# A change to a kernel

A Trainium2 kernel in raw Bass. Each change is traced through the code before it is run; then its result is given, and at the end why.

## The inputs

From the reference program:

~~~python
kernel_name = 'mk_perceiver_d1_seqx_r8_d2a0ea'
~~~

The reference program's inputs, by name, type and shape:

~~~text
x: float32 [128, 32, 128]
ctx_768: float32 [128, 257, 96]
L0_xattn_Wq: float32 [128, 1024]
L0_xattn_Wk: float32 [96, 1024]
L0_xattn_Wv: float32 [96, 1024]
L0_xattn_Wo: float32 [1024, 128]
L0_xattn_bo: float32 [128]
L0_attn_mix_k: float32 [1, 1, 128]
L0_attn_mix_v: float32 [1, 1, 128]
L0_attn_mix_r: float32 [1, 1, 128]
L0_attn_W_key: float32 [128, 128]
L0_attn_W_value: float32 [128, 128]
L0_attn_W_receptance: float32 [128, 128]
L0_attn_W_output: float32 [128, 128]
L0_attn_time_decay: float32 [16]
L0_attn_time_first: float32 [16]
L0_ffn_Wr: float32 [8, 128]
L0_ffn_br: float32 [8]
L0_ffn_W1: float32 [8, 512, 128]
L0_ffn_b1: float32 [8, 512]
L0_ffn_W2: float32 [8, 128, 512]
L0_ffn_b2: float32 [8, 128]
~~~

## The kernel

This version passes the check below. Parts that the changes do not touch are left out, as marked.

~~~python
from contextlib import ExitStack
import concourse.bass as bass
from concourse import mybir
ALU = mybir.AluOpType
ACT = mybir.ActivationFunctionType
# ... lines 6 to 11 stand in the diff
def wait(eng, sem, value):
    if isinstance(value, int) and value <= 0:
        return
    eng.wait_ge(sem, value)
class Chain:
    def __init__(self, eng, sem):
        self.eng, self.sem, self.base, self.count = eng, sem, 0, 0
    def at(self, base):
        self.base, self.count = base, 0
    def link(self, ins):
        self.count += 1
        ins.then_inc(self.sem, 1)
        self.eng.wait_ge(self.sem, self.base + self.count)
    def mark(self, ins):
        self.count += 1
        ins.then_inc(self.sem, 1)
def perceiver_layer_kernel(nc, x, ctx, Wq, Wk, Wv, Wo, bo, mix_k, mix_v, mix_r, W_key, W_value,
                           W_rec, W_out, decay, first, Wr, br, W1, b1, W2, b2, out):
    B, N, C = x.shape
    _, M, CC = ctx.shape
    HD = Wq.shape[1]
    H = 16
    D = HD // H
    SCALE = float(D) ** -0.5
    TOK = B * N
    G = TOK // P
    GB = P // N
# ... lines 39 to 44 left out
    CH = 8
    CT = G // CH
    SEQ = CT * GB
    T = CT * P
    E = Wr.shape[0]
    FF = W1.shape[1]
    FC = FF // P
# ... lines 52 to 57 stand in the diff
    def sem(name):
# ... lines 59 to 65 stand in the diff
        stats = sb("stats", [P, G, 6])
        mean = sb("mean", [P, G])
        std = sb("std", [P, G])
        rst = sb("rst", [P, G])
        tmpv = sb("tmpv", [P, G])
        varp = sb("varp", [P, G])
        xn = sb("xn", [P, 2, CT, C])
# ... lines 73 to 79 left out
        s_out = sem("s_out")
# ... lines 81 to 125 left out
        s_tab = sem("s_tab")
        s_texp = sem("s_texp")
        s_tdve = sem("s_tdve")
        s_ln2 = sem("s_ln2")
# ... lines 130 to 139 stand in the diff
            return arena.enter_context(nc.sbuf_tensor(name, shape, dt))
        x1h = asb("x1h", [P, TOK], F16)
        x1l = asb("x1l", [P, TOK], F16)
        bob = asb("bob", [P, C])
        Ahi = asb("Ahi", [P, H, CC], F16)
        Alo = asb("Alo", [P, H, CC], F16)
        Bhi = asb("Bhi", [CC, H, C], F16)
        Blo = asb("Blo", [CC, H, C], F16)
        raw = asb("raw", [P, NP2, GB, MC + 1, CC])
# ... lines 149 to 175 left out
        wqT = warena.enter_context(nc.sbuf_tensor("wqT", [P, H // 2, P], F32))
        wkT = warena.enter_context(nc.sbuf_tensor("wkT", [P, H // 2, CC], F32))
        wvT = warena.enter_context(nc.sbuf_tensor("wvT", [P, H // 2, CC], F32))
# ... lines 179 to 181 left out
        def lsb(name, shape, dt=F32):
            return late.enter_context(nc.sbuf_tensor(name, shape, dt))
# ... lines 184 to 200 left out
        dmx = lsb("dmx", [P, T])
        ekv = lsb("ekv", [P, T])
        fab = lsb("fab", [P, 2, T])
        cs = lsb("cs", [P, 2, SEQ, N + 1])
        sraw = lsb("sraw", [P, 2, T])
        scl = lsb("scl", [P, 2, T])
        sst = lsb("sst", [P, 2, T])
        num = lsb("num", [P, T])
# ... lines 209 to 238 stand in the diff
            return buf[:, :, :].rearrange("p (q two) c -> p two q c", two=2)[:, k % 2, 4 * (k // 2):4 * (k // 2) + 4, :]
        def where(it, j):
            return 8 * it + j, 2 * it + j // GB, j % GB, (j // GB) % NP2
        def pe_ctxT(n, s8, s4):
# ... lines 243 to 245 left out
            for half, src in enumerate((chi, clo)):
# ... lines 247 to 284 left out
        def pe_y(g, gp):
            wait(nc.tensor, s_Ol, GB * (g + 1))
# ... lines 287 to 298 left out
        def exists(n, last=B):
            return not isinstance(n, int) or 0 <= n < last
# ... lines 301 to 333 left out
        def act_step(it, j):
            n, g, jj, gp = where(it, j)
            if exists(n - 1):
                wait(nc.scalar, s_PV, n - 2)
                for c in range(MC):
                    wait(nc.scalar, s_T, MC * (n - 1) + c + 1)
                    nc.scalar.activation(Th[:, n_par(j - 1), c, :], bank[4 + c][:, :], ACT.Copy).then_inc(s_Th, 1)
            for t in range(QT):
                if exists(n + 1):
# ... lines 343 to 345 left out
                    nc.scalar.activation(Pe[:, n_par(j + 1), t, :], bank[SB[t]][:, 0:M], ACT.Exp,
                                         bias=nmax[:, n_par(j + 1), t:t + 1],
# ... lines 348 to 350 left out
            if exists(n - 1):
# ... lines 352 to 354 left out
                nc.scalar.activation(Oh[:, ((j - 1) // GB) % NP2, :, ((j - 1) % GB) * N:((j - 1) % GB + 1) * N],
                                     bank[6][0:CC, :].rearrange("p (h t) -> p h t", h=H), ACT.Copy).then_inc(s_Oh, 1)
        def q_view(buf, par, c):
            return buf[:, par, :, c * P:(c + 1) * P].rearrange("p b (h t) -> p h b t", h=QT)
        def act_q(k, par, c):
            wait(nc.scalar, s_q, k + 1)
            wait(nc.scalar, s_S, QT * (k - c) - QT * GB)
            nc.scalar.activation(q_view(qh, par, c), bank[3][0:CC, :].rearrange("p (h b t) -> p h b t", h=QT, b=GB),
                                 ACT.Copy).then_inc(s_qh, 1)
        def dve_q(k, par, c):
            wait(nc.vector, s_qh, k + 1)
            nc.vector.tensor_tensor(q_view(ql, par, c), bank[3][0:CC, :].rearrange("p (h b t) -> p h b t", h=QT, b=GB),
                                    q_view(qh, par, c), ALU.subtract).then_inc(s_ql, 1)
        def dve_step(it, j):
# ... lines 369 to 371 left out
            for kind, t in (("max", 0), ("max", 1), ("low", 0), ("max", 2), ("low", 1), ("max", 3)):
                if kind == "low" and exists(n - 1):
                    wait(nc.vector, s_Th, MC * (n - 1) + t + 1)
                    nc.vector.tensor_tensor(Tl[:, n_par(j - 1), t, :], bank[4 + t][:, :], Th[:, n_par(j - 1), t, :],
                                            ALU.subtract).then_inc(s_Tl, 1)
# ... lines 377 to 390 left out
            if exists(n - 1):
                wait(nc.vector, s_Oh, n)
                sl = (slice(None), ((j - 1) // GB) % NP2, slice(None), slice(((j - 1) % GB) * N, ((j - 1) % GB + 1) * N))
                nc.vector.tensor_tensor(Ol[sl], bank[6][0:CC, :].rearrange("p (h t) -> p h t", h=H), Oh[sl],
                                        ALU.subtract).then_inc(s_Ol, 1)
            if jj == 1 and exists(g - 1, G):
                wait(nc.vector, s_y, g)
                tile = X[:, bass.ds(g - 1, 1), :].rearrange("p o c -> p (o c)")
                nc.vector.tensor_tensor(tile, tile, bank[3][:, 0:C], ALU.add).then_inc(s_res, 1)
# ... lines 400 to 411 left out
        def pool_step(it, j):
            n, g, jj, gp = where(it, j)
            if exists(n + 1):
# ... lines 415 to 423 left out
                nc.gpsimd.tensor_tensor(e12[:, par, 0:R3:2, :], lastcol.unsqueeze(1).broadcast_to([P, 2, QT]),
                                        one[:, 0:1].unsqueeze(2).broadcast_to([P, 2, QT]), ALU.mult).then_inc(s_ehi, 1)
                wait(nc.gpsimd, s_ehi, n + 2)
                nc.gpsimd.tensor_tensor(e12[:, par, 1, :], lastcol, e12[:, par, 0, :], ALU.subtract).then_inc(s_elo, 1)
            if exists(n + 4):
                if (j + 4) % GB == 0:
                    wait(nc.gpsimd, s_ctx[((j + 4) // GB) % NP2], 32 * (it + 1 + ((j + 4) // GB - ((j + 4) // GB) % NP2) // NP2))
                pool_prep(n + 4, (j + 4) % NC8, ((j + 4) // GB) % NP2, (j + 4) % GB)
        def pipeline(eng, step):
            for j in range(-1, 7):
                step(0, j)
            with eng.Fori(1, B // 8 - 1) as it:
                for j in range(-1, 7):
                    step(it, j)
            for j in range(-1, 10):
                step(B // 8 - 1, j)
        def over_chunks(eng):
            def run(body):
                body(0)
# ... lines 443 to 448 stand in the diff
            def _(i):
                for t in range(CT):
                    nc.vector.bn_stats(stats[:, bass.ds(CT * i + t, 1), :].rearrange("p o s -> p (o s)"),
                                       X[:, bass.ds(CT * i + t, 1), :].rearrange("p o c -> p (o c)"))\
                        .then_inc(chain.sem, 1)
            chain.at(base + G)
            nc.vector.wait_ge(chain.sem, base + G)
            chain.mark(nc.vector.tensor_tensor(tmpv[:, :], stats[:, :, 1], stats[:, :, 4], ALU.add))
# ... lines 457 to 461 left out
        def dve_rstd(chain, phase):
            nc.vector.tensor_tensor(varp[:, :], varp[:, :], tmpv[:, :], ALU.add).then_inc(s_var, 1)
# ... lines 464 to 485 left out
        def _(sp):
            sp.dma_start(X[:, :, :], xt_dram).then_inc(s_x, 16)
            sp.dma_start(wq_r[:, :], Wq).then_inc(s_w, 16)
            sp.dma_start(wk_r[:, :], Wk).then_inc(s_w, 16)
            sp.dma_start(wv_r[:, :], Wv).then_inc(s_w, 16)
            sp.dma_start(wo_r[:, :, :], Wo.rearrange("(a p) c -> p a c", p=P)).then_inc(s_w, 16)
            sp.dma_start(bob[:, :], bo.rearrange("(o c) -> o c", o=1).broadcast_to([P, C])).then_inc(s_bo, 16)
            sp.dma_start(c256[:, :], ctx[:, LAST, :]).then_inc(s_c256, 16)
            sp.wait_ge(s_raw0, 2)
            def load_ctx(g, par):
                b0 = GB * g
                wait(sp, s_clo, GB * (g - 1))
                sp.dma_start(raw[:, par, :, 0:MC, :], ctx_main[:, bass.ds(b0, GB), :, :]).then_inc(s_ctx[par], 16)
                sp.dma_start(raw[0:1, par, :, MC, :], ctx[bass.ds(b0, GB), LAST:M, :].rearrange("b o c -> o b c"))\
                    .then_inc(s_ctx[par], 16)
            def load_z(g, par):
                wait(sp, s_PV, GB * (g - 1))
                for t in range(QT):
                    sp.dma_start(Z[t:LR:QT, par, :, t, :], zdram[:, bass.ds(GB * g, GB), :]).then_inc(s_z[par], 16)
            load_ctx(0, 0)
            load_ctx(1, 1)
            sp.wait_ge(s_ch, 2)
            for r, part in enumerate((c256h, c256h, c256l)):
                sp.dma_start(zdram[r], part[:, :]).then_inc(s_zd, 16)
            sp.wait_ge(s_zd, 16 * R3)
# ... lines 511 to 516 left out
            sp.wait_ge(s_res, G)
            for i, w in enumerate((W_key, W_value, W_rec, W_out)):
                sp.dma_start(w2r[:, i, :], w).then_inc(s_w2, 16)
            for i, m in enumerate((mix_k, mix_v, mix_r)):
                sp.dma_start(mix[:, i:i + 1], col(m)).then_inc(s_w2, 16)
# ... lines 522 to 541 stand in the diff
            nc.gpsimd.memset(one[:, :], 1.0).then_inc(s_id, 1)
            nc.gpsimd.memset(raw[:, :, :, MC, :], 0.0).then_inc(s_raw0, 1)
            nc.gpsimd.memset(Z[:, :, :, :, :], 0.0).then_inc(s_raw0, 1)
            pool.wait_ge(s_id, 2)
            nc.gpsimd.affine_select(out=identf[:, :], in_=identf[:, :], compare_op=ALU.not_equal, fill=1.0,
                                    base=0, pattern=[[-1, P]], channel_multiplier=1).then_inc(s_const, 1)
            pool.wait_ge(s_const, 1)
            nc.gpsimd.tensor_copy(ident[:, :], identf[:, :]).then_inc(s_const, 1)
# ... lines 550 to 553 left out
            nc.gpsimd.tensor_tensor(c256l[:, :], c256[:, :], c256h[:, :], ALU.subtract).then_inc(s_ch, 1)
# ... lines 555 to 558 left out
            pool.wait_ge(s_xn1, CH)
            nc.gpsimd.tensor_tensor(X[:, :, :], X[:, :, :], bob[:, :].unsqueeze(1).broadcast_to([P, G, C]), ALU.add)\
                .then_inc(s_bo, 1)
            pipeline(nc.gpsimd, pool_step)
            pool.wait_ge(s_res, G)
            nc.gpsimd.iota(tt[:, :], pattern=[[1, N + 1]], base=0, channel_multiplier=0,
                           allow_small_or_imprecise_dtypes=True).then_inc(s_tab, 1)
            nc.gpsimd.iota(desc[:, :], pattern=[[-1, E]], base=E, channel_multiplier=0,
# ... lines 567 to 582 stand in the diff
                pool.wait_ge(s_m["xc"], i + 1)
                for k in range(3):
                    last = nc.gpsimd.tensor_tensor(tmp3[:, k, :].rearrange("p (s n) -> p s n", n=N), xT33[:, :, 0:N],
                                                   omm[:, k:k + 1].unsqueeze(2).broadcast_to([P, SEQ, N]), ALU.mult)
                last.then_inc(s_m["tmp"], 1)
                for k in range(2):
                    pool.wait_ge(s_m["cs"], 2 * i + k + 1)
# ... lines 590 to 595 stand in the diff
            for k in range(6):
                act.wait_ge(s_wT, k + 1)
                dst, w = ((wqT, P), (wkT, CC), (wvT, CC))[k // 2]
                nc.scalar.activation(dst[:, 4 * (k % 2):4 * (k % 2) + 4, :],
                                     bank[k % 2][:, 0:4 * w].rearrange("p (a c) -> p a c", a=4), ACT.Copy)\
                    .then_inc(s_wTc, 1)
            for k in range(8):
# ... lines 603 to 607 left out
                else:
                    nc.scalar.activation(heads(Bhi, k - 4),
                                         bank[2 + k % 2][0:CC, :].rearrange("p (a c) -> p a c", a=4), ACT.Copy)\
                        .then_inc(s_abh, 1)
            @over_chunks(act)
            def _(i):
                act.wait_ge(s_x1T, i + 1)
                nc.scalar.activation(x1h[:, bass.ds(T * i, T)], bank[4][:, :], ACT.Copy).then_inc(s_x1h, 1)
            for c in range(QT):
# ... lines 617 to 622 stand in the diff
            nc.scalar.activation(nlw[:, :], dcy[:, :], ACT.Exp).then_inc(s_texp, 1)
            act.wait_ge(s_tdve, 1)
            act.wait_ge(s_tab, 1)
            nc.scalar.activation(apw[:, :], tt[:, :], ACT.Exp, scale=nlw2[:, 0:1])\
                .then_inc(s_texp, 1)
            @over_chunks(act)
            def _(i):
                act.wait_ge(s_m["xT"], i + 1)
                wait(act, s_m["mix"], i)
                nc.scalar.activation(xT33[:, :, 1:N + 1], bank[0][:, :].rearrange("p (s n) -> p s n", n=N), ACT.Copy)\
                    .then_inc(s_m["xc"], 1)
                act.wait_ge(s_m["kvr"], 3 * i + 1)
                wait(act, s_m["res"], i)
# ... lines 636 to 664 stand in the diff
            pe.wait_ge(s_w, 16 * 4)
            for k in range(6):
                src, w = ((wq_r, P), (wk_r, CC), (wv_r, CC))[k // 2]
                wait(pe, s_wTc, k - 1)
                for a in range(4):
                    p = 4 * (k % 2) + a
                    last = nc.tensor.transpose(bank[k % 2][:, a * w:(a + 1) * w], src[:, p * P:(p + 1) * P],
                                               identf[0:w, 0:w])
                last.then_inc(s_wT, 1)
            pe.wait_ge(s_wTc, 6)
            for k in range(8):
                wait(pe, s_abl, k - 1)
                for a in range(4):
                    lo, pair = (k % 2) * D, (k % 4) // 2 * 4 + a
# ... lines 679 to 690 left out
            pe.wait_ge(s_x1l, CH)
            pe.wait_ge(s_abl, 8)
            pe_ctxT(0, 0, 0)
            for c in range(QT):
                pe_q(c, c, slice(0, P))
            pe.wait_ge(s_ql, QT)
            pipeline(nc.tensor, pe_step)
            pe.wait_ge(s_res, G)
            pe.wait_ge(s_w2, 16 * (7 + 2 * HS))
# ... lines 700 to 707 stand in the diff
                pe_norm_T(0, 0, s_m["xT"])
                for k in range(3):
                    pe.wait_ge(s_m["mix"], i + 1)
                    nc.tensor.matmul(bank[1 + k][:, :], w2T[:, k, :], xm3[:, k, :], start=True, stop=True)\
                        .then_inc(s_m["kvr"], 1)
                pe.wait_ge(s_m["ek"], i + 1)
                nc.tensor.matmul(bank[4][:, :], blk[:, :], ek[:, :], start=True, stop=True).then_inc(s_m["sum"], 1)
                pe.wait_ge(s_m["o"], i + 1)
                for t in range(CT):
# ... lines 717 to 765 stand in the diff
            dve.wait_ge(s_x, 16)
            dve_stats(chain, 0)
            dve_rstd(chain, 1)
            for k in range(8):
                dve.wait_ge(s_abh, k + 1)
                if k < 4:
                    nc.vector.scalar_tensor_tensor(heads(Alo, k), bank[2 + k % 2][:, 0:4 * CC].rearrange("p (a c) -> p a c", a=4),
                                                   SCALE, heads(Ahi, k), ALU.mult, ALU.subtract).then_inc(s_abl, 1)
                else:
                    nc.vector.tensor_tensor(heads(Blo, k - 4), bank[2 + k % 2][0:CC, :].rearrange("p (a c) -> p a c", a=4),
                                            heads(Bhi, k - 4), ALU.subtract).then_inc(s_abl, 1)
            @over_chunks(dve)
            def _(i):
# ... lines 779 to 781 left out
                nc.vector.tensor_tensor(x1l[:, bass.ds(T * i, T)], bank[4][:, :], x1h[:, bass.ds(T * i, T)],
                                        ALU.subtract).then_inc(s_x1l, 1)
# ... lines 784 to 788 left out
            dve.wait_ge(s_res, G)
            base = LS
            dve_stats(chain, base)
            dve_rstd(chain, 2)
            dve.wait_ge(s_w2, 16 * (7 + 2 * HS))
            chain.link(nc.vector.tensor_scalar(omm[:, :], mix[:, :], -1.0, 1.0, ALU.mult, ALU.add))
            dve.wait_ge(s_texp, 1)
# ... lines 796 to 802 stand in the diff
            def _(i):
                m.at(per * i)
                dve_norm(i, 0, s_m["xn"])
                dve.wait_ge(s_m["tmp"], i + 1)
                for k in range(3):
                    last = nc.vector.scalar_tensor_tensor(xm3[:, k, :].rearrange("p (s n) -> p s n", n=N),
# ... lines 809 to 811 left out
                last.then_inc(s_m["mix"], 1)
                v3 = lambda a: a.rearrange("p (s n) -> p s n", n=N)
                inv = iap[:, 1:N + 1].unsqueeze(1).broadcast_to([P, SEQ, N])
                dve.wait_ge(s_m["ek"], i + 1)
                dve.wait_ge(s_m["kvr"], 3 * i + 2)
                m.link(nc.vector.tensor_tensor(ekv[:, :], ek[:, :], bank[2][:, :], ALU.mult))
                m.mark(nc.vector.tensor_tensor(v3(fab[:, 0, :]), v3(ekv[:, :]), inv, ALU.mult))
                dve.wait_ge(s_m["sum"], i + 1)
                m.link(nc.vector.tensor_tensor(v3(fab[:, 1, :]), v3(bank[4][:, :]), inv, ALU.mult))
                wait(dve, s_m["st"], 2 * i)
                for k in range(2):
# ... lines 823 to 825 left out
                    last.then_inc(s_m["cs"], 1)
                for k in range(2):
                    dve.wait_ge(s_m["st"], 2 * i + k + 1)
                    m.link(nc.vector.tensor_scalar(scl[:, k, :], sraw[:, k, :], -FMAX, FMAX, ALU.max, ALU.min))
                    m.link(nc.vector.scalar_tensor_tensor(sst[:, k, :], sraw[:, k, :], FMAX, scl[:, k, :],
                                                          ALU.is_le, ALU.mult))
                m.mark(nc.vector.scalar_tensor_tensor(num[:, :], ekv[:, :], nlw[:, 1:2], sst[:, 0, :], ALU.mult, ALU.add))
                m.link(nc.vector.scalar_tensor_tensor(den[:, :], bank[4][:, :], nlw[:, 1:2], sst[:, 1, :],
                                                      ALU.mult, ALU.add))
                m.link(nc.vector.tensor_scalar(dmx[:, :], den[:, :], 1e-6, None, ALU.max))
                dve.wait_ge(s_m["er"], i + 1)
                m.link(nc.vector.scalar_tensor_tensor(rec[:, :], er[:, :], 1.0, dmx[:, :], ALU.add, ALU.mult))
                m.link(nc.vector.reciprocal(den[:, :], rec[:, :]))
# ... lines 839 to 876 stand in the diff
        'L0_ffn_Wr', 'L0_ffn_br', 'L0_ffn_W1', 'L0_ffn_b1', 'L0_ffn_W2', 'L0_ffn_b2']
_OUTS = [((128, 32, 128), 'float32')]
def kernel(**inputs):
    import numpy as _np
# ... lines 881 to 895 left out
~~~

## The check

Each version is built for the chip and then run in the instruction-level simulator with its race detector on. The run must end, and the outputs must be finite and agree with the reference within bounds. A version can fail by a data race, a semaphore race, a deadlock, NaN or inf, wrong values, a read of memory that it has not written, or a refusal by the build. The simulator fills memory that was never written with NaN and refuses most reads of bytes that still belong to an earlier tile.

## Change 1, to the kernel above

~~~diff
--- before.py
+++ after.py
@@ -6,6 +6,8 @@
 AX = mybir.AxisListType
 F32 = mybir.dt.float32
 F16 = mybir.dt.float16
+I32 = mybir.dt.int32
+U32 = mybir.dt.uint32
 P = 128
 EPS = 1e-5
 FMAX = 3.4028234663852886e38
@@ -52,6 +54,10 @@
     HS = C // H
     R3 = 3
     LR = R3 * QT
+    RW = C + 3
+    NT = G + E
+    UN = 4
+    FAR = 1 << 20
     top = ExitStack()
     def sb(name, shape, dt=F32):
         return top.enter_context(nc.sbuf_tensor(name, shape, dt))
@@ -59,7 +65,8 @@
         return top.enter_context(nc.semaphore(name))
     with top:
         bank = [top.enter_context(nc.psum_tensor(f"bank{i}", [P, 512], F32)) for i in range(8)]
-        X = sb("X", [P, G, C])
+        R = sb("R", [P, G, RW])
+        X = R[:, :, 0:C]
         identf = sb("identf", [P, P])
         one = sb("one", [P, 1])
         ident = sb("ident", [P, P], F16)
@@ -130,10 +137,26 @@
         s_m = {n: sem("m_" + n) for n in ("xn", "xT", "xc", "tmp", "mix", "kvr", "ek", "er", "er1", "sum",
                                           "cs", "st", "o", "y", "res", "ch")}
         s_w3 = sem("s_w3")
-        s_w3e = [sem(f"s_w3e{i}") for i in range(2)]
+        s_w3r = sem("s_w3r")
         s_w3T = sem("s_w3T")
-        s_w3Tc = sem("s_w3Tc")
-        s_f = {n: sem("f_" + n) for n in ("xn", "xT", "xc", "lg", "h", "hr", "y", "acc", "ch", "eq")}
+        s_w3h = sem("s_w3h")
+        s_w3l = sem("s_w3l")
+        s_small = sem("s_small")
+        s_smallT = sem("s_smallT")
+        s_ftab = sem("s_ftab")
+        s_fill = sem("s_fill")
+        s_row = sem("s_row")
+        s_hot = sem("s_hot")
+        s_cnt = sem("s_cnt")
+        s_pos = sem("s_pos")
+        s_te = sem("s_te")
+        s_sorted = sem("s_sorted")
+        s_route = sem("s_route")
+        s_ysum = sem("s_ysum")
+        s_f = {n: sem("f_" + n) for n in ("xn", "xT", "xc", "lg", "rt")}
+        s_xs = [sem(f"s_xs{u}") for u in range(4)]
+        s_store = [sem(f"s_store{u}") for u in range(4)]
+        s_t = {n: sem("t_" + n) for n in ("xn", "xT", "xh", "xl", "h", "hr", "hh", "hl", "y", "sum", "out")}
         block = top.enter_context(nc.Block())
         arena = ExitStack()
         def asb(name, shape, dt=F32):
@@ -209,30 +232,61 @@
         den = lsb("den", [P, T])
         rec = lsb("rec", [P, T])
         oT = lsb("oT", [P, T])
-        w1r = lsb("w1r", [P, 2, FC, C])
-        w2fr = lsb("w2fr", [P, 2, FF])
-        W1T = lsb("W1T", [P, E, FF])
-        W2T = lsb("W2T", [P, E, FC, C])
+        w1r = lsb("w1r", [P, FC, C])
+        w2fr = lsb("w2fr", [P, FF])
+        W1h = lsb("W1h", [P, E, FF], F16)
+        W1l = lsb("W1l", [P, E, FF], F16)
+        W2h = lsb("W2h", [P, E, FF], F16)
+        W2l = lsb("W2l", [P, E, FF], F16)
         wrr = lsb("wrr", [E, C])
         wrT = lsb("wrT", [P, E])
         brb = lsb("brb", [P, E])
         b1r = lsb("b1r", [E * FC, P])
         b1T = lsb("b1T", [P, E * FC])
-        b2r = lsb("b2r", [1, E * C])
-        ones1 = lsb("ones1", [1, P])
+        b2b = lsb("b2b", [P, E, C])
         desc = lsb("desc", [P, E])
+        tri = lsb("tri", [P, P], F16)
+        onesh = lsb("onesh", [P, P], F16)
+        onesr = lsb("onesr", [P, G])
+        kk = lsb("kk", [P, E, G])
+        ti = lsb("ti", [P, NT, E])
+        fill = lsb("fill", [P, RW])
         x3T = lsb("x3T", [P, T])
-        lg = lsb("lg", [P, CT, E])
-        eq = lsb("eq", [P, CT, E])
-        wt = lsb("wt", [P, CT, E])
-        mx = lsb("mx", [P, CT])
-        hb = lsb("hb", [P, 2, FC, T])
+        lg = lsb("lg", [P, G, E])
+        eq = lsb("eq", [P, G, E])
+        wt = lsb("wt", [P, G, E])
+        hot = lsb("hot", [P, G, E], F16)
+        mx = lsb("mx", [P, G])
+        cnt = lsb("cnt", [P, G, E])
+        run = lsb("run", [P, G, E])
+        before = lsb("before", [P, G, E])
+        slot = lsb("slot", [P, G, E])
+        gt = lsb("gt", [P, E, G])
+        tiles = lsb("tiles", [P, E])
+        ends = lsb("ends", [P, E])
+        offs = lsb("offs", [P, E])
+        ge = lsb("ge", [P, NT, E])
+        te = lsb("te", [P, NT])
+        tei = lsb("tei", [P, NT], I32)
+        posf = lsb("posf", [P, G])
+        pos = lsb("pos", [P, G], U32)
+        xs = lsb("xs", [P, UN, RW])
+        xsn = lsb("xsn", [P, 2, C])
+        xsh = lsb("xsh", [P, 2, P], F16)
+        xsl = lsb("xsl", [P, 2, P], F16)
+        hr = lsb("hr", [P, 2, FC, P])
+        hh = lsb("hh", [P, 2, FC, P], F16)
+        hl = lsb("hl", [P, 2, FC, P], F16)
+        ysum = lsb("ysum", [P, 2, C])
+        yout = lsb("yout", [P, UN, C])
+        idx = lsb("idx", [P, UN], U32)
         late.close()
         bankh = [b[:, :].bitcast(F16) for b in bank]
         zdram = nc.dram_tensor("last_rows", [R3, B, CC], F16, kind="Internal").ap()
         SB = (0, 1, 2, 0)
         xt_dram = x.rearrange("(g b) n c -> (b n) g c", b=GB)
-        out_dram = out.rearrange("(g b) n c -> (b n) g c", b=GB)
+        out_rows = out.rearrange("b n c -> (b n) c")
+        sorted_rows = nc.dram_tensor("sorted_rows", [NT * P, RW], F32, kind="Internal").ap()
         ctx_main = ctx[:, 0:MC * P, :].rearrange("b (p s) c -> p b s c", s=MC)
         col = lambda a: a.rearrange("a b c -> c (a b)")
         def heads(buf, k):
@@ -443,6 +497,14 @@
                 with eng.Fori(1, CH) as i:
                     body(i)
             return run
+        def over_tiles(eng, step):
+            for u in range(-1, 2 * UN - 1):
+                step(0, u)
+            with eng.Fori(2, NT // UN) as it:
+                for u in range(-1, UN - 1):
+                    step(it, u)
+            for u in range(UN - 1, UN + 2):
+                step(NT // UN - 1, u)
         LS = G + 6 + 5
         def dve_stats(chain, base):
             @over_chunks(nc.vector)
@@ -522,20 +584,29 @@
             for i, v in enumerate((decay, first)):
                 for a in range(HS):
                     sp.dma_start(dcy[a:P:HS, i:i + 1], v.rearrange("(h o) -> h o", o=1)).then_inc(s_w2, 16)
-            sp.dma_start(wrr[:, :], Wr).then_inc(s_w3, 16)
+            sp.dma_start(wrr[:, :], Wr).then_inc(s_small, 16)
+            sp.dma_start(b1r[:, :], b1.rearrange("e (f p) -> (e f) p", p=P)).then_inc(s_small, 16)
             sp.dma_start(brb[:, :], br.rearrange("(o e) -> o e", o=1).broadcast_to([P, E])).then_inc(s_w3, 16)
-            sp.dma_start(b1r[:, :], b1.rearrange("e (f p) -> (e f) p", p=P)).then_inc(s_w3, 16)
-            sp.dma_start(b2r[:, :], b2.rearrange("(o e) d -> o (e d)", o=1)).then_inc(s_w3, 16)
-            for e in range(E):
-                if e >= 2:
-                    sp.wait_ge(s_w3T, 1 + 2 * (e - 1))
-                sp.dma_start(w1r[:, e % 2, :, :], W1[e].rearrange("(f p) d -> p f d", p=P)).then_inc(s_w3e[e % 2], 16)
-                sp.dma_start(w2fr[:, e % 2, :], W2[e]).then_inc(s_w3e[e % 2], 16)
+            sp.dma_start(b2b[:, :, :], b2.rearrange("(o e) d -> o e d", o=1).broadcast_to([P, E, C])).then_inc(s_w3, 16)
+            sp.wait_ge(s_ftab, 7)
+            sp.dma_start(sorted_rows.rearrange("(t p) c -> p t c", p=P),
+                         fill[:, :].unsqueeze(1).broadcast_to([P, NT, RW])).then_inc(s_fill, 16)
             @over_chunks(sp)
             def _(i):
-                sp.wait_ge(s_f["acc"], E * (i + 1))
-                sp.dma_start(out_dram[:, bass.ds(CT * i, CT), :], X[:, bass.ds(CT * i, CT), :]).then_inc(s_out, 16)
-            sp.wait_ge(s_out, 16 * CH)
+                wait(sp, s_w3T, 2 * i)
+                sp.dma_start(w1r[:, :, :], W1[bass.ds(i, 1)].rearrange("e (f p) d -> p (e f) d", p=P)).then_inc(s_w3r, 16)
+                sp.dma_start(w2fr[:, :], W2[bass.ds(i, 1)].rearrange("e d f -> d (e f)")).then_inc(s_w3r, 16)
+            sp.wait_ge(s_sorted, 16 * G)
+            def load_tile(s, u):
+                wait(sp, s_t["sum"], s - UN + 1)
+                sp.dma_start(xs[:, u, :], sorted_rows[bass.ds(P * s, P), :]).then_inc(s_xs[u], 16)
+            for u in range(UN):
+                load_tile(u, u)
+            with sp.Fori(1, NT // UN) as i:
+                for u in range(UN):
+                    load_tile(UN * i + u, u)
+            for u in range(UN):
+                sp.wait_ge(s_store[u], 16 * (NT // UN))
         @block.gpsimd
         def _(pool):
             nc.gpsimd.memset(identf[:, :], 0.0).then_inc(s_id, 1)
@@ -567,16 +638,30 @@
                            allow_small_or_imprecise_dtypes=True).then_inc(s_tab, 1)
             nc.gpsimd.memset(xT33[:, :, :], 0.0).then_inc(s_tab, 1)
             nc.gpsimd.memset(cs[:, :, :, :], 0.0).then_inc(s_tab, 1)
-            nc.gpsimd.memset(ones1[:, :], 1.0).then_inc(s_tab, 1)
             nc.gpsimd.memset(onesn[:, :], 1.0).then_inc(s_tab, 1)
             nc.gpsimd.memset(blk[:, :], 1.0).then_inc(s_tab, 1)
-            pool.wait_ge(s_tab, 7)
+            pool.wait_ge(s_tab, 6)
             bv = blk[:, :].rearrange("p (h a) -> p h a", a=HS)
             nc.gpsimd.affine_select(out=bv, in_=bv, compare_op=ALU.is_ge, fill=0.0, base=0,
                                     pattern=[[-HS, H], [0, HS]], channel_multiplier=1).then_inc(s_tab, 1)
-            pool.wait_ge(s_tab, 8)
+            pool.wait_ge(s_tab, 7)
             nc.gpsimd.affine_select(out=bv, in_=bv, compare_op=ALU.is_ge, fill=0.0, base=HS - 1,
                                     pattern=[[HS, H], [0, HS]], channel_multiplier=-1).then_inc(s_tab, 1)
+            nc.gpsimd.memset(tri[:, :], 1.0).then_inc(s_ftab, 1)
+            nc.gpsimd.memset(onesh[:, :], 1.0).then_inc(s_ftab, 1)
+            nc.gpsimd.memset(onesr[:, :], 1.0).then_inc(s_ftab, 1)
+            nc.gpsimd.memset(fill[:, 0:RW - 1], 0.0).then_inc(s_ftab, 1)
+            nc.gpsimd.iota(kk[:, :, :], pattern=[[0, E], [P, G]], base=0, channel_multiplier=0,
+                           allow_small_or_imprecise_dtypes=True).then_inc(s_ftab, 1)
+            nc.gpsimd.iota(ti[:, :, :], pattern=[[1, NT], [0, E]], base=0, channel_multiplier=0,
+                           allow_small_or_imprecise_dtypes=True).then_inc(s_ftab, 1)
+            nc.gpsimd.iota(fill[:, RW - 1:RW], pattern=[[1, 1]], base=FAR, channel_multiplier=1,
+                           allow_small_or_imprecise_dtypes=True).then_inc(s_ftab, 1)
+            nc.gpsimd.iota(R[:, :, RW - 1], pattern=[[P, G]], base=0, channel_multiplier=1,
+                           allow_small_or_imprecise_dtypes=True).then_inc(s_ftab, 1)
+            pool.wait_ge(s_ftab, 8)
+            nc.gpsimd.affine_select(out=tri[:, :], in_=tri[:, :], compare_op=ALU.is_gt, fill=0.0, base=0,
+                                    pattern=[[1, P]], channel_multiplier=-1).then_inc(s_ftab, 1)
             @over_chunks(nc.gpsimd)
             def _(i):
                 pool.wait_ge(s_tdve, 1)
@@ -590,6 +675,26 @@
                     nc.gpsimd.tensor_tensor(sraw[:, k, :].rearrange("p (s n) -> p s n", n=N), cs[:, k, :, 0:N],
                                             apw[:, 0:N].unsqueeze(1).broadcast_to([P, SEQ, N]), ALU.mult)\
                         .then_inc(s_m["st"], 1)
+            pool.wait_ge(s_fill, 16)
+            pool.wait_ge(s_row, 2)
+            pool.wait_ge(s_pos, 1)
+            for g in range(G):
+                nc.gpsimd.indirect_dma_start(sorted_rows, bass.IndirectOffsetOnAxis(ap=pos[:, g:g + 1], axis=0),
+                                             R[:, g, :], None, bounds_check=NT * P - 1).then_inc(s_sorted, 16)
+            def pool_tile(it, u):
+                s = UN * it + u
+                wait(pool, s_t["out"], min(s - 1, NT) if isinstance(s, int) else s - 1)
+                if exists(s, NT):
+                    wait(pool, s_t["y"], s - 1)
+                    wait(pool, s_t["hh"], s + 1)
+                    nc.gpsimd.tensor_tensor(hl[:, u % 2, :, :], hr[:, u % 2, :, :], hh[:, u % 2, :, :], ALU.subtract)\
+                        .then_inc(s_t["hl"], 1)
+                if exists(s - 2, NT):
+                    v = (u - 2) % UN
+                    nc.gpsimd.indirect_dma_start(out_rows, bass.IndirectOffsetOnAxis(ap=idx[:, v:v + 1], axis=0),
+                                                 yout[:, v, :], None, bounds_check=TOK - 1, oob_is_err=False)\
+                        .then_inc(s_store[v], 16)
+            over_tiles(pool, pool_tile)
         @block.scalar
         def _(act):
             act_std(1)
@@ -617,6 +722,9 @@
                 act_q(c, 0, c)
             pipeline(nc.scalar, act_step)
             act_std(2)
+            act.wait_ge(s_smallT, 1)
+            nc.scalar.activation(wrT[:, :], bank[0][:, 0:E], ACT.Copy).then_inc(s_smallT, 1)
+            nc.scalar.activation(b1T[:, :], bank[0][:, E:E + E * FC], ACT.Copy).then_inc(s_smallT, 1)
             act.wait_ge(s_w2T, 1)
             nc.scalar.activation(w2T[:, :, :].rearrange("p a c -> p (a c)"), bank[1][:, :], ACT.Copy).then_inc(s_w2Tc, 1)
             act.wait_ge(s_w2, 16 * (7 + 2 * HS))
@@ -636,29 +744,34 @@
                 nc.scalar.activation(ek[:, :], bank[1][:, :], ACT.Exp).then_inc(s_m["ek"], 1)
                 act.wait_ge(s_m["kvr"], 3 * i + 3)
                 nc.scalar.activation(er[:, :], bank[3][:, :], ACT.Exp, scale=-1.0).then_inc(s_m["er"], 1)
+                for k, dst in enumerate((W1h, W2h)):
+                    act.wait_ge(s_w3T, 2 * i + k + 1)
+                    nc.scalar.activation(dst[:, bass.ds(i, 1), :].rearrange("p o f -> p (o f)"), bank[6 + k][:, :],
+                                         ACT.Copy).then_inc(s_w3h, 1)
             act_std(3)
-            act.wait_ge(s_w3T, 1)
-            nc.scalar.activation(wrT[:, :], bank[0][:, 0:E], ACT.Copy).then_inc(s_w3Tc, 1)
-            nc.scalar.activation(b1T[:, :], bank[0][:, E:E + E * FC], ACT.Copy).then_inc(s_w3Tc, 1)
-            for e in range(E):
-                act.wait_ge(s_w3T, 2 + 2 * e)
-                nc.scalar.activation(W1T[:, e, :], bank[1][:, :], ACT.Copy).then_inc(s_w3Tc, 1)
-                act.wait_ge(s_w3T, 3 + 2 * e)
-                nc.scalar.activation(W2T[:, e, :, :].rearrange("p f c -> p (f c)"), bank[2][:, :], ACT.Copy)\
-                    .then_inc(s_w3Tc, 1)
-            act.wait_ge(s_w3Tc, 2 + 2 * E)
             @over_chunks(act)
             def _(i):
                 act.wait_ge(s_f["xT"], i + 1)
-                wait(act, s_f["y"], E * i)
+                wait(act, s_f["rt"], i)
                 nc.scalar.activation(x3T[:, :], bank[0][:, :], ACT.Copy).then_inc(s_f["xc"], 1)
-                for e in range(E):
-                    if e >= 2:
-                        act.wait_ge(s_f["y"], E * i + e - 1)
+            act.wait_ge(s_te, 1)
+            act.wait_ge(s_f["lg"], CH)
+            def act_tile(it, u):
+                s = UN * it + u
+                if exists(s, NT):
+                    e = act.value_load(tei[0:1, bass.ds(s, 1)], min_val=0, max_val=E - 1)
+                    wait(act, s_t["h"], s + 1)
+                    wait(act, s_t["hl"], s - 1)
+                    act.wait_ge(s_smallT, 3)
                     for f in range(FC):
-                        act.wait_ge(s_f["h"], E * FC * i + FC * e + f + 1)
-                        nc.scalar.activation(hb[:, e % 2, f, :], bank[2 + f][:, :], ACT.Relu,
-                                             bias=b1T[:, FC * e + f:FC * e + f + 1]).then_inc(s_f["hr"], 1)
+                        last = nc.scalar.activation(hr[:, u % 2, f, :], bank[2 + u % 2][:, f * P:(f + 1) * P], ACT.Relu,
+                                                    bias=b1T[:, bass.ds(FC * e + f, 1)])
+                    last.then_inc(s_t["hr"], 1)
+                if exists(s + 1, NT):
+                    wait(act, s_t["xT"], s + 2)
+                    wait(act, s_t["h"], s)
+                    nc.scalar.activation(xsh[:, (u + 1) % 2, :], bank[(u + 1) % 2][:, 0:P], ACT.Copy).then_inc(s_t["xh"], 1)
+            over_tiles(act, act_tile)
         @block.tensor
         def _(pe):
             pe.wait_ge(s_const, 2)
@@ -700,8 +813,12 @@
             for a in range(4):
                 last = nc.tensor.transpose(bank[1][:, a * P:(a + 1) * P], w2r[:, a, :], identf[:, :])
             last.then_inc(s_w2T, 1)
+            pe.wait_ge(s_small, 32)
+            nc.tensor.transpose(bank[0][:, 0:E], wrr[:, :], identf[0:E, 0:E])
+            nc.tensor.transpose(bank[0][:, E:E + E * FC], b1r[:, :], identf[0:E * FC, 0:E * FC]).then_inc(s_smallT, 1)
             pe.wait_ge(s_w2Tc, 1)
-            pe.wait_ge(s_tab, 9)
+            pe.wait_ge(s_smallT, 3)
+            pe.wait_ge(s_tab, 8)
             @over_chunks(pe)
             def _(i):
                 pe.wait_ge(s_m["xn"], i + 1)
@@ -717,49 +834,63 @@
                     last = nc.tensor.matmul(bank[5][:, t * P:(t + 1) * P], oT[:, t * P:(t + 1) * P], w2T[:, 3, :],
                                             start=True, stop=True)
                 last.then_inc(s_m["y"], 1)
-            pe.wait_ge(s_w3, 16 * 4)
-            pe.wait_ge(s_m["res"], CH)
-            nc.tensor.transpose(bank[0][:, 0:E], wrr[:, :], identf[0:E, 0:E])
-            nc.tensor.transpose(bank[0][:, E:E + E * FC], b1r[:, :], identf[0:E * FC, 0:E * FC]).then_inc(s_w3T, 1)
-            for e in range(E):
-                pe.wait_ge(s_w3e[e % 2], 32 * (e // 2 + 1))
-                wait(pe, s_w3Tc, 2 + 2 * e if e else 0)
+                pe.wait_ge(s_w3r, 32 * (i + 1))
+                wait(pe, s_w3l, 2 * i)
                 for f in range(FC):
-                    last = nc.tensor.transpose(bank[1][:, f * P:(f + 1) * P], w1r[:, e % 2, f, :], identf[:, :])
+                    last = nc.tensor.transpose(bank[6][:, f * P:(f + 1) * P],
+                                               w1r[:, f, :], identf[:, :])
                 last.then_inc(s_w3T, 1)
                 for f in range(FC):
-                    last = nc.tensor.transpose(bank[2][:, f * P:(f + 1) * P], w2fr[:, e % 2, f * P:(f + 1) * P],
+                    last = nc.tensor.transpose(bank[7][:, f * P:(f + 1) * P],
+                                               w2fr[:, f * P:(f + 1) * P],
                                                identf[:, :])
                 last.then_inc(s_w3T, 1)
-            pe.wait_ge(s_w3Tc, 2 + 2 * E)
             @over_chunks(pe)
             def _(i):
                 pe.wait_ge(s_f["xn"], i + 1)
                 pe_norm_T(0, 0, s_f["xT"])
                 pe.wait_ge(s_f["xc"], i + 1)
+                wait(pe, s_f["lg"], i)
                 for t in range(CT):
                     last = nc.tensor.matmul(bank[1][:, t * E:(t + 1) * E], x3T[:, t * P:(t + 1) * P], wrT[:, :],
                                             start=True, stop=True)
-                last.then_inc(s_f["lg"], 1)
-                for e in range(E + 1):
-                    if e < E:
-                        for f in range(FC):
-                            if e:
-                                pe.wait_ge(s_f["hr"], E * FC * i + FC * (e - 1) + f + 1)
-                            nc.tensor.matmul(bank[2 + f][:, :], W1T[:, e, f * P:(f + 1) * P], x3T[:, :],
-                                             start=True, stop=True).then_inc(s_f["h"], 1)
-                    if e:
-                        y = e - 1
-                        pe.wait_ge(s_f["hr"], E * FC * i + FC * e)
-                        if y >= 2:
-                            pe.wait_ge(s_f["acc"], E * i + y - 1)
-                        for t in range(CT):
-                            o = bank[6 + y % 2][:, t * P:(t + 1) * P]
-                            for f in range(FC):
-                                nc.tensor.matmul(o, hb[:, y % 2, f, t * P:(t + 1) * P], W2T[:, y, f, :],
-                                                 start=(f == 0), stop=False)
-                            last = nc.tensor.matmul(o, ones1[:, :], b2r[:, y * C:(y + 1) * C], start=False, stop=True)
-                        last.then_inc(s_f["y"], 1)
+                last.then_inc(s_f["rt"], 1)
+            pe.wait_ge(s_hot, 1)
+            for k, m in enumerate((tri, onesh)):
+                nc.tensor.matmul(bank[2 + k][:, 0:G * E], m[:, :], hot[:, :, :].rearrange("p g e -> p (g e)"),
+                                 start=True, stop=True).then_inc(s_cnt, 1)
+            pe.wait_ge(s_te, 1)
+            def pe_tile(it, u):
+                s = UN * it + u
+                if exists(s, NT):
+                    e = pe.value_load(tei[0:1, bass.ds(s, 1)], min_val=0, max_val=E - 1)
+                    wait(pe, s_t["xl"], s + 1)
+                    wait(pe, s_t["hr"], s - 1)
+                    pe.wait_ge(s_w3l, 2 * E)
+                    for f in range(FC):
+                        for k, (w, a) in enumerate(((W1h, xsh), (W1h, xsl), (W1l, xsh))):
+                            last = nc.tensor.matmul(bank[2 + u % 2][:, f * P:(f + 1) * P],
+                                                    w[:, bass.ds(e, 1), f * P:(f + 1) * P].rearrange("p o c -> p (o c)"),
+                                                    a[:, u % 2, :], start=(k == 0), stop=(k == 2))
+                    last.then_inc(s_t["h"], 1)
+                if exists(s + 1, NT):
+                    v = (u + 1) % 2
+                    wait(pe, s_t["xn"], s + 2)
+                    wait(pe, s_t["xl"], s)
+                    nc.tensor.transpose(bank[v][:, 0:P], xsn[:, v, :], identf[:, :]).then_inc(s_t["xT"], 1)
+                if exists(s - 1, NT):
+                    v = (u - 1) % 2
+                    e = pe.value_load(tei[0:1, bass.ds(s - 1, 1)], min_val=0, max_val=E - 1)
+                    wait(pe, s_t["hl"], s)
+                    wait(pe, s_t["sum"], s - 2)
+                    pe.wait_ge(s_w3l, 2 * E)
+                    for f in range(FC):
+                        for k, (a, w) in enumerate(((hh, W2h), (hh, W2l), (hl, W2h))):
+                            last = nc.tensor.matmul(bank[4 + v][:, 0:C], a[:, v, f, :],
+                                                    w[:, bass.ds(e, 1), f * P:(f + 1) * P].rearrange("p o c -> p (o c)"),
+                                                    start=(f == 0 and k == 0), stop=(f == FC - 1 and k == 2))
+                    last.then_inc(s_t["y"], 1)
+            over_tiles(pe, pe_tile)
         @block.vector
         def _(dve):
             chain = Chain(dve, s_ln)
@@ -796,7 +927,7 @@
             nc.vector.tensor_scalar(nlw2[:, :], nlw[:, :], -1.0, None, ALU.mult).then_inc(s_tdve, 1)
             dve.wait_ge(s_texp, 2)
             chain.link(nc.vector.reciprocal(iap[:, :], apw[:, :]))
-            dve.wait_ge(s_tab, 9)
+            dve.wait_ge(s_tab, 8)
             m = Chain(dve, s_m["ch"])
             per = 12
             @over_chunks(dve)
@@ -839,38 +970,95 @@
                 nc.vector.tensor_tensor(oT[:, :], num[:, :], den[:, :], ALU.mult).then_inc(s_m["o"], 1)
                 assert m.count == per
                 dve.wait_ge(s_m["y"], i + 1)
-                xc = X[:, bass.ds(CT * i, CT), :].rearrange("p t c -> p (t c)")
-                nc.vector.tensor_tensor(xc, xc, bank[5][:, :], ALU.add).then_inc(s_m["res"], 1)
+                xc = X[:, bass.ds(CT * i, CT), :]
+                nc.vector.tensor_tensor(xc, xc, bank[5][:, :].rearrange("p (t c) -> p t c", t=CT), ALU.add)\
+                    .then_inc(s_m["res"], 1)
+                for k, (hi, lo) in enumerate(((W1h, W1l), (W2h, W2l))):
+                    dve.wait_ge(s_w3h, 2 * i + k + 1)
+                    e = (slice(None), bass.ds(i, 1), slice(None))
+                    nc.vector.tensor_tensor(lo[e].rearrange("p o f -> p (o f)"), bank[6 + k][:, :],
+                                            hi[e].rearrange("p o f -> p (o f)"), ALU.subtract).then_inc(s_w3l, 1)
             dve.wait_ge(s_m["res"], CH)
             dve_stats(chain, base + LS + 2)
             dve_rstd(chain, 3)
-            dve.wait_ge(s_w3, 16 * 4)
-            f = Chain(dve, s_f["ch"])
-            per3 = 5
+            nc.vector.tensor_copy(R[:, :, C], mean[:, :]).then_inc(s_row, 1)
+            nc.vector.tensor_copy(R[:, :, C + 1], rst[:, :]).then_inc(s_row, 1)
+            dve.wait_ge(s_w3, 32)
             @over_chunks(dve)
             def _(i):
-                f.at(per3 * i)
+                wait(dve, s_f["xT"], i)
                 dve_norm(i, 0, s_f["xn"])
-                dve.wait_ge(s_f["lg"], i + 1)
-                f.link(nc.vector.tensor_tensor(lg[:, :, :], bank[1][:, 0:CT * E].rearrange("p (t e) -> p t e", e=E),
-                                               brb[:, :].unsqueeze(1).broadcast_to([P, CT, E]), ALU.add))
-                f.link(nc.vector.tensor_reduce(mx[:, :], lg[:, :, :], AX.X, ALU.max))
-                f.link(nc.vector.tensor_tensor(eq[:, :, :], lg[:, :, :], mx[:, :].unsqueeze(2).broadcast_to([P, CT, E]),
-                                               ALU.is_equal))
-                f.link(nc.vector.tensor_tensor(wt[:, :, :], eq[:, :, :], desc[:, :].unsqueeze(1).broadcast_to([P, CT, E]),
-                                               ALU.mult))
-                f.link(nc.vector.tensor_reduce(mx[:, :], wt[:, :, :], AX.X, ALU.max))
-                nc.vector.tensor_tensor(eq[:, :, :], wt[:, :, :], mx[:, :].unsqueeze(2).broadcast_to([P, CT, E]),
-                                        ALU.is_equal).then_inc(s_f["eq"], 1)
-                dve.wait_ge(s_f["eq"], i + 1)
-                for e in range(E):
-                    dve.wait_ge(s_f["y"], E * i + e + 1)
-                    wait(dve, s_f["acc"], E * i + e)
-                    for t in range(CT):
-                        xc = X[:, bass.ds(CT * i + t, 1), :].rearrange("p o c -> p (o c)")
-                        last = nc.vector.scalar_tensor_tensor(xc, bank[6 + e % 2][:, t * P:(t + 1) * P],
-                                                              eq[:, t, e:e + 1], xc, ALU.mult, ALU.add)
-                    last.then_inc(s_f["acc"], 1)
+                dve.wait_ge(s_f["rt"], i + 1)
+                nc.vector.tensor_tensor(lg[:, bass.ds(CT * i, CT), :],
+                                        bank[1][:, 0:CT * E].rearrange("p (t e) -> p t e", e=E),
+                                        brb[:, :].unsqueeze(1).broadcast_to([P, CT, E]), ALU.add)\
+                    .then_inc(s_f["lg"], 1)
+            dve.wait_ge(s_f["lg"], CH)
+            r = Chain(dve, s_route)
+            r.link(nc.vector.tensor_reduce(mx[:, :], lg[:, :, :], AX.X, ALU.max))
+            r.link(nc.vector.tensor_tensor(eq[:, :, :], lg[:, :, :], mx[:, :].unsqueeze(2).broadcast_to([P, G, E]),
+                                           ALU.is_equal))
+            r.link(nc.vector.tensor_tensor(wt[:, :, :], eq[:, :, :], desc[:, :].unsqueeze(1).broadcast_to([P, G, E]),
+                                           ALU.mult))
+            r.link(nc.vector.tensor_reduce(mx[:, :], wt[:, :, :], AX.X, ALU.max))
+            nc.vector.tensor_tensor(hot[:, :, :], wt[:, :, :], mx[:, :].unsqueeze(2).broadcast_to([P, G, E]),
+                                    ALU.is_equal).then_inc(s_hot, 1)
+            dve.wait_ge(s_cnt, 2)
+            r.link(nc.vector.tensor_copy(cnt[:, :, :].rearrange("p g e -> p (g e)"), bank[3][:, 0:G * E]))
+            for e in range(E):
+                r.mark(nc.vector.tensor_tensor_scan(run[:, :, e], onesr[:, :], cnt[:, :, e], 0.0, ALU.mult, ALU.add))
+            dve.wait_ge(s_route, r.count)
+            r.mark(nc.vector.tensor_tensor(before[:, :, :], run[:, :, :], cnt[:, :, :], ALU.subtract))
+            r.link(nc.vector.tensor_tensor(gt[:, :, :], run[:, G - 1, :].unsqueeze(2).broadcast_to([P, E, G]), kk[:, :, :],
+                                           ALU.is_gt))
+            r.link(nc.vector.tensor_reduce(tiles[:, :], gt[:, :, :], AX.X, ALU.add))
+            r.link(nc.vector.tensor_tensor_scan(ends[:, :], onesr[:, 0:E], tiles[:, :], 0.0, ALU.mult, ALU.add))
+            r.mark(nc.vector.tensor_tensor(ge[:, :, :], ti[:, :, :], ends[:, :].unsqueeze(1).broadcast_to([P, NT, E]),
+                                           ALU.is_ge))
+            r.link(nc.vector.tensor_tensor(offs[:, :], ends[:, :], tiles[:, :], ALU.subtract))
+            r.link(nc.vector.scalar_tensor_tensor(before[:, :, :], offs[:, :].unsqueeze(1).broadcast_to([P, G, E]), float(P),
+                                                  before[:, :, :], ALU.mult, ALU.add))
+            r.link(nc.vector.tensor_tensor(slot[:, :, :], bank[2][:, 0:G * E].rearrange("p (g e) -> p g e", e=E),
+                                           before[:, :, :], ALU.add))
+            r.link(nc.vector.tensor_tensor(slot[:, :, :], slot[:, :, :], hot[:, :, :], ALU.mult))
+            r.link(nc.vector.tensor_reduce(posf[:, :], slot[:, :, :], AX.X, ALU.add))
+            nc.vector.tensor_copy(pos[:, :], posf[:, :]).then_inc(s_pos, 1)
+            r.link(nc.vector.tensor_reduce(te[:, :], ge[:, :, :], AX.X, ALU.add))
+            nc.vector.tensor_scalar(tei[:, :], te[:, :], float(E - 1), None, ALU.min).then_inc(s_te, 1)
+            dve.wait_ge(s_te, 1)
+            def dve_tile(it, u):
+                s = UN * it + u
+                if exists(s + 1, NT):
+                    v, w = (u + 1) % 2, (u + 1) % UN
+                    wait(dve, s_xs[w], 16 * (it + 1 + (u + 1) // UN))
+                    wait(dve, s_t["xT"], s)
+                    nc.vector.tensor_scalar(xsn[:, v, :], xs[:, w, 0:C], xs[:, w, C:C + 1], xs[:, w, C + 1:C + 2],
+                                            ALU.subtract, ALU.mult).then_inc(s_t["xn"], 1)
+                if exists(s, NT):
+                    v = u % 2
+                    wait(dve, s_t["hr"], s + 1)
+                    wait(dve, s_t["y"], s - 1)
+                    nc.vector.tensor_copy(hh[:, v, :, :], hr[:, v, :, :]).then_inc(s_t["hh"], 1)
+                if exists(s + 1, NT):
+                    v = (u + 1) % 2
+                    wait(dve, s_t["xh"], s + 2)
+                    wait(dve, s_t["h"], s)
+                    nc.vector.tensor_tensor(xsl[:, v, :], bank[v][:, 0:P], xsh[:, v, :], ALU.subtract)\
+                        .then_inc(s_t["xl"], 1)
+                if exists(s - 1, NT):
+                    v, w = (u - 1) % 2, (u - 1) % UN
+                    wait(dve, s_t["y"], s)
+                    wait(dve, s_t["out"], s - 2)
+                    nc.vector.tensor_tensor(ysum[:, v, :], bank[4 + v][:, 0:C], xs[:, w, 0:C], ALU.add)\
+                        .then_inc(s_ysum, 1)
+                    e = dve.value_load(tei[0:1, bass.ds(s - 1, 1)], min_val=0, max_val=E - 1)
+                    wait(dve, s_store[w], 16 * (it + (u - 1) // UN))
+                    nc.vector.tensor_copy(idx[:, w:w + 1], xs[:, w, RW - 1:RW]).then_inc(s_t["sum"], 1)
+                    wait(dve, s_ysum, s)
+                    nc.vector.tensor_tensor(yout[:, w, :], ysum[:, v, :],
+                                            b2b[:, bass.ds(e, 1), :].rearrange("p o c -> p (o c)"), ALU.add)\
+                        .then_inc(s_t["out"], 1)
+            over_tiles(dve, dve_tile)
 _INS = ['x', 'ctx_768', 'L0_xattn_Wq', 'L0_xattn_Wk', 'L0_xattn_Wv', 'L0_xattn_Wo', 'L0_xattn_bo',
         'L0_attn_mix_k', 'L0_attn_mix_v', 'L0_attn_mix_r', 'L0_attn_W_key', 'L0_attn_W_value',
         'L0_attn_W_receptance', 'L0_attn_W_output', 'L0_attn_time_decay', 'L0_attn_time_first',
~~~

### Trace

1. The hunks, in order.
- Integer dtypes and the constants RW = C+3, NT = G+E, UN = 4 and FAR are added.
- `X` becomes a view of `R` [P,G,RW].
- Semaphores are replaced, and the late buffers are resized.
- DRAM `sorted_rows` [NT*P, RW] is new, and so is `over_tiles`.
- SP loads small weights, writes the fill rows, streams W1/W2 during the mixer, then loads sorted tiles.
- Pool drops one s_tab memset, builds tables, scatters 32 groups, computes `hl` and scatters outputs.
- ACT, PE and DVE move the weight transposes into the mixer (banks 6, 7). They route all tokens (banks 0 to 3) and run a tile pipeline (banks 0 to 5).

2. Sizes. TOK = 4096, P = 128, G = 32, GB = 4, CH = 8, CT = 4, T = 512. `W1[bass.ds(i, 1)]` runs over the CH chunks, so E must be 8. bank[6] filled by FC*P = 512 gives FC = 4. NT is 40, RW is 131. The late set loses about 21 KiB (`hb`, half of `w1r`/`w2fr`, `ones1`) and gains about 30 KiB. The whole total cannot be formed from the printed lines.

3. s_tab: does 8 still match? Increments are tt, desc, xT33, cs, onesn, blk = 6, then select 7, select 8. The waits 6, 7 and 8 agree with this.

4. s_ftab: four memsets, kk, ti, fill's id (7), R's id (8), tri select (9). SP waits 7 before reading `fill`, and Pool's increments come in its program order. PE reads `tri` and DVE reads `onesr`, `kk`, `ti` with no s_ftab wait. Is that a race? Every s_m["tmp"] increment is on a Pool instruction issued after these. A Pool instruction completes when all eight cores are done, and each core takes its instructions in order (the Trainium skill, GPSIMD Engine Reference). DVE waits `s_m["tmp"], i + 1`; PE reads `tri` only after s_hot from DVE. The order is therefore transitive.

5. Small weights. PE waits s_small 32 and transposes into bank[0][:, 0:40], s_smallT 1. ACT waits 1 and makes it 2 and 3; PE waits 3 before pe_norm_T overwrites bank 0. ACT's increments cannot precede the value 1, so no wait is met by the wrong one.

6. Weight streaming. SP waits s_w3T 2i before reloading. PE waits s_w3r 32(i+1) and s_w3l 2i. ACT waits 2i+1 then 2i+2, DVE s_w3h 2i+1 and 2i+2. Chunk 0: PE starts unguarded on banks 6 and 7, last used before s_res = G. Chunk 7: w3T 16, w3l 16 = 2E. Cycle? ACT reaches the W1h wait after `er`; PE transposes after `y`, which needs DVE's `o`, which needs `er`. None of these depends on the W1h copy, so no cycle forms.

7. `X` as a view. The residual add keeps three dims because 131-element rows do not merge. Size-1 merges such as `X[:, bass.ds(CT * i + t, 1), :].rearrange("p o c -> ...")` and `w[:, bass.ds(e, 1), f * P:(f + 1) * P]` have an outer step unequal to the run. Their count is one, so the address set is representable; the builder's treatment is not printed. dve_norm's use of X is left out too.

8. Row tails. `R[:, :, C]` copies mean and `R[:, :, C + 1]` copies rst. dve_rstd's end is left out; formerly a normalisation reading rst followed with only an unrelated s_w3 wait printed. Whether rst's wait sits inside dve_rstd or in dve_norm cannot be seen. The id is 128g+p, and xt_dram puts token (4g+b)*32+n at partition 32b+n of group g, the same number.

9. Logits. DVE waits s_f["xT"] i before reusing xn, ACT waits rt i before x3T, PE waits lg i before bank 1. Chunk 0 follows the mixer through s_f["xn"]; chunk 7 ends with lg = 8. Nothing overlaps.

10. Routing arithmetic. tri keeps column − row > 0, so the matmul counts earlier partitions; onesh gives group totals. The scan gives ones*state + cnt, a cumulative sum. `before` = run − cnt. tiles = number of 128g below the total = its ceiling in tiles. The sum is at most 39, within 40. te counts ends ≤ t, capped at 7. The position is offs*128 + before + within, unique and below 5120. Does each dependent DVE operation wait? `mark` adds to count and the next `link` waits for the whole count; after the eight scans there is `dve.wait_ge(s_route, r.count)`. posf is linked before the `pos` copy, te before `tei`. These are covered.

11. Scatter. Pool waits s_fill 16, s_row 2, s_pos 1 and earlier s_ftab 8. The 32 scatters hit distinct rows and share s_sorted; SP waits the full 512, so partial counts cannot satisfy it. Unused rows keep zeros and id 2^20+p, finite and out of bounds for the output scatter with `oob_is_err=False`.

12. over_tiles: s = −1..6, then it = 2..9 with u = −1..2 gives 7..38, then 39, 40, 41. In the loop s+1 ≤ 39 and s−2 ≥ 5, so `exists` being True for symbols is right. Since UN is 4, u parity equals s parity.

13. Tile buffers at step s.
- xs reload of tile s waits sum ≥ s−3, tile s−4 finished. s_xs wait at it=2, u=−1: tile 8, slot 0, 16*3, its third load.
- xsn waits xT ≥ s; bank v waits xl ≥ s, with xsl the last reader after xsh.
- xsh and xsl wait h ≥ s; bank 2+u%2 waits hr ≥ s−1.
- hr waits hl ≥ s−1, and hl itself waited hh. hh and hl wait y ≥ s−1.
- bank 4+v waits sum ≥ s−2; the ysum add precedes the idx copy that increments, on the same strict-FIFO queue.
- ysum waits out ≥ s−2, read back after s_ysum ≥ s. idx and yout wait s_store: it=2, u=−1, tile 6, 16*1, the store of tile 2.
All agree, at s = 40 and 41 as well: y 40, out min(40, 40).

14. Deadlock in the pipeline? Pool at s waits out ≥ s−1, produced by DVE step s−1 from PE's y of tile s−2, needing hl of s−2 from Pool step s−2. DVE step s−1 first needs hr of s−1, needing h from PE step s−1, needing xl of s−1 from DVE step s−2. Each arrow goes to an earlier step or an earlier part of the same one, so it advances. At s = 0 and 1 the small waits are skipped.

15. Banks at entry. PE waits s_te before the tiles, after DVE's reads of banks 1, 2, 3; bank 0 was released by xc. Can h's four groups in one bank disturb each other? Each finishes before the next `start`, which clears bits, not data (the Trainium skill, PSUM). Completed columns survive.

16. Operands and values. W1h [c, ff] by xsh [c, tok] gives [ff, tok] with bias b1T[FC*e+f]. hh [ff, tok] by W2h [ff, c] gives [tok, c]. fp16 hi/lo pairs drop the lo·lo term. Each DVE instruction has at most one PSUM tensor input; Pool reads only SBUF. `tei` is ordered by s_te on ACT, PE and DVE.

17. Weighing. No printed line yields a fault. The riskiest access is the sorted tile reload against the DVE readers, closed by `wait(sp, s_t["sum"], s - UN + 1)`. Remaining doubts are the hidden rst wait, size-1 merges, register use, and treatment of concurrent indirect scatters. The forecast is a pass.

Verdict before the run: it passes the check (chance of passing: 73 in 100).

### Result

The version passed the check.

## Why change 1 passed

A near version failed with a data race:

~~~text
RaceCondition: Single-core race (core 0)
WRITE(idx) without proper synchronization with prior op READ(idx) that updates s_store0 to 16, but this WRITE only waited on s_store0 >= 0.
Prior Instruction I-771 :  PL DMACopy out=[dt.float32@out_0_dram_set:[[128, 4096], [1, 128]]] in=[dt.float32@yout_set:[[512, 128], [1, 128]], dt.uint32@idx_set:[[4, 128], [1, 1]], R[Pool_val_4095_769]] queue=qPoolDynamic mode=Copy oob_is_err=False cce_op=AluOpType.bypass single_packet=False ant_dge_precooked=False  update:S[s_store0]+=16
Current Instruction I-7563 : DVE TensorCopy out=[dt.uint32@idx_set:[[4, 128], [1, 1]]] in=[dt.float32@xs_set+130:[[524, 128], [1, 1]]]  update:S[t_sum]++1
~~~

From that version to this one:

~~~diff
--- before.py
+++ after.py
@@ -504,5 +504,5 @@
                 for u in range(-1, UN - 1):
                     step(it, u)
-            for u in (UN - 1, UN):
+            for u in range(UN - 1, UN + 2):
                 step(NT // UN - 1, u)
         LS = G + 6 + 5
@@ -684,13 +684,12 @@
             def pool_tile(it, u):
                 s = UN * it + u
+                wait(pool, s_t["out"], min(s - 1, NT) if isinstance(s, int) else s - 1)
                 if exists(s, NT):
+                    wait(pool, s_t["y"], s - 1)
                     wait(pool, s_t["hh"], s + 1)
-                    wait(pool, s_t["y"], s - 1)
                     nc.gpsimd.tensor_tensor(hl[:, u % 2, :, :], hr[:, u % 2, :, :], hh[:, u % 2, :, :], ALU.subtract)\
                         .then_inc(s_t["hl"], 1)
-                if exists(s - 1, NT):
-                    pass
-                    pool.wait_ge(s_sorted, 16 * G)
-                    v = (u - 1) % UN
+                if exists(s - 2, NT):
+                    v = (u - 2) % UN
                     nc.gpsimd.indirect_dma_start(out_rows, bass.IndirectOffsetOnAxis(ap=idx[:, v:v + 1], axis=0),
                                                  yout[:, v, :], None, bounds_check=TOK - 1, oob_is_err=False)\
~~~

The easiest place to break is the output scatter, where Pool's DMA reads `idx` and `yout` just written by DVE. `wait(pool, s_t["out"], min(s - 1, NT) if isinstance(s, int) else s - 1)` keeps it right. At step s the store takes tile s−2, and out ≥ s−1 means tiles 0 to s−2 are finished. DVE increments `out` on the `yout` add, after the `idx` copy for that tile.

The near version had no such wait. It stored tile s−1 behind `pool.wait_ge(s_sorted, 16 * G)` and the `hh` wait. `hh` ≥ 2 at step 1 is met earlier in DVE step 1 than tile 0's `idx` copy, so nothing ordered the DMA after the copy. DVE's own wait for tile 0 is 16*(0+0) = 0, skipped; the message says "only waited on s_store0 >= 0". It names I-771, reading `idx`, and I-7563, DVE's `idx` write; tile 0 is the likely pair.

The deciding rule comes from the message: a write and a read of the same bytes by different engines need proper synchronization between them. The reverse wait on `s_store` covers only reuse of a slot.

Storing one step later needs the longer tail `range(UN - 1, UN + 2)`: s = 41 stores tile 39 with out ≥ 40.

On a chip. No chip run of this version is shown, and a pass in the simulator leaves that open.

The trace in hindsight. The forecast was right. Steps 13 and 14 carried it, but only in part: step 13 checks slot reuse through `s_store` and the final count "out min(40, 40)", and step 14 uses "Pool at s waits out ≥ s−1" for deadlock alone. Neither says that this wait orders the DMA's reads of `idx` and `yout` after DVE's writes, and step 17 names the `xs` reload as riskiest instead. Recounted: steps 7 to 38 in the loop, 39 to 41 after it, at most 39 tiles, 512 for `s_sorted`. Steps 2, 7 and 8 rested on left-out lines or an unprinted builder rule; the pass settles space, the size-1 merges and the hidden `rst` wait for the check.

To carry over. When a pipeline hands a buffer from one engine to another engine's DMA, check the wait for "filled" as well as the wait for "free", above all on the first tile, where the slot-reuse wait is zero and skipped.
